# A change to a kernel

A Trainium2 kernel in raw Bass for eight cores. Each change is traced through the code before it is run; then its result is given, and at the end why.

## The inputs

From the reference program:

~~~python
kernel_name = 'mk_xattn_ffn_d2_seqx_r8_b441b2'
~~~

The reference program's inputs, by name, type and shape, before any split over the cores:

~~~text
x: float32 [16, 64, 512]
ctx_4096: float32 [16, 64, 512]
pos_BxS2: int32 [16, 64]
mask_BxSxS2_ik0: int32 [16, 64, 64]
L0_xattn_Wq: float32 [512, 4096]
L0_xattn_Wk: float32 [512, 1024]
L0_xattn_Wv: float32 [512, 1024]
L0_xattn_Wo: float32 [4096, 512]
L0_ffn_w_gate: float32 [256, 512]
L0_ffn_s_wgate: float32 [256]
L0_ffn_w_up: float32 [256, 512]
L0_ffn_s_wup: float32 [256]
L0_ffn_w_down: float32 [512, 256]
L0_ffn_s_wdown: float32 [512]
L0_ffn_inv_gate: float32 [512]
L0_ffn_inv_up: float32 [512]
L0_ffn_inv_inter: float32 [256]
L1_xattn_Wq: float32 [1536, 512]
L1_xattn_Wk: float32 [384, 512]
L1_xattn_Wv: float32 [384, 512]
L1_xattn_Wo: float32 [512, 1536]
L1_ffn_gate: float32 [8, 16]
L1_ffn_kernel: float32 [512, 512]
L1_ffn_bias: float32 [512]
L1_ffn_lora_A: float32 [16, 32, 512]
L1_ffn_lora_B: float32 [16, 512, 32]
L1_ffn_lora_A_shared: float32 [32, 512]
L1_ffn_lora_B_shared: float32 [512, 32]
~~~

## The kernel

This version passes the check below. Parts that the changes do not touch are left out, as marked.

~~~python
from contextlib import ExitStack
import concourse.bass as bass
from concourse import mybir
P = 128
F32 = mybir.dt.float32
F32R = mybir.dt.float32r
BF16 = mybir.dt.bfloat16
I32 = mybir.dt.int32
U32 = mybir.dt.uint32
ALU = mybir.AluOpType
ACT = mybir.ActivationFunctionType
AX = mybir.AxisListType.X
CORES = 8
B, S, E = 16, 64, 512
NB = B // CORES
KE = E // P
MAX_POS = 512
EPS = 1e-5
QMAX = 127.0
ROUND = 12582912.0
LIMIT = 10.0
INTER = 256
NLORA, RANK = 16, 32
HIDDEN = -1e18
D0, G0 = 128, 8
D1, G1 = 96, 4
HPG = 4
SCALE0, SCALE1 = float(D0) ** -0.5, float(D1) ** -0.5
THIRDS = 3
OUT_PARTS = 2
WARM_FIRST, WARM_X = 14, 5
WARM_STEP = 4
GROUPS = G0 + G1
RAW_SLOTS, RING_SLOTS = 9, 3
UNITS_SPLIT = (0, 1, 2, 3, 4, 5)
CHUNKS = [("K0", P, KE, E)]
OUT_LAG = 3
SIDE = ["V0", "K1", "V1"] + [f"o{_g}" for _g in range(G0)]
# ... lines 39 to 45 left out
NAMES = [c[0] for c in CHUNKS]
SHAPE = {c[0]: c[1:] for c in CHUNKS}
WHOLE = ["K0", "V0", "q0", "q1", "K1", "q2", "V1"] + [_n for _g in range(OUT_LAG, G0) for _n in (f"q{_g}", f"o{_g - OUT_LAG}") if _n not in [f"o{_u}" for _u in UNITS_SPLIT]]
WHOLE += [f"o{_u}" for _u in range(G0 - OUT_LAG, G0) if _u not in UNITS_SPLIT] + [f"r{_g}" for _g in range(G1)] + [f"p{_g}" for _g in range(G1)] + ["KN"]
KEPT = ["KX", "VX"]
RAWS = [n for n in NAMES if n not in KEPT]
SPLIT = [f"o{_u}" for _u in UNITS_SPLIT] + ["GU", "DN"]
FOLDED = ["A", "B"]
PARTS = [(n, h) for n in SPLIT for h in range(2)]
KEYS_QUERIES = ["K0", "q0", "q1", "K1"] + [f"q{g}" for g in range(2, G0)]
PROJ = [n for n in WHOLE if n[0] in "KVq" and n != "KN"] + ["KX", "VX", "KL", "r0", "VL", "r1", "r2", "r3"]
TURNS = ["KX", "inter", "x2", "KL", "r0", "r1", "r2", "r3", "x3"]
ROTATED = KEYS_QUERIES
STAGED = KEYS_QUERIES + ["KX", "KL", "r0", "r1", "r2", "r3"]
ROW_PARTS = [("inv_gate", E), ("inv_up", E), ("inv_inter", INTER), ("s_gate_up", 2 * INTER), ("s_down", E), ("bias", E)]
# ... lines 61 to 66 left out
def need(eng, sem, value):
    if value > 0:
        eng.wait_ge(sem, value)
def build(nc, x, ctxT, pos, mask, table, rows, gcol, eye32, las, lbs, w, out):
    with ExitStack() as ctx:
        def sb(name, shape, dt=F32):
            return ctx.enter_context(nc.sbuf_tensor(name, shape, dt))
        def sem(name):
            return ctx.enter_context(nc.semaphore(name))
        def bank(name, n=1):
            return ctx.enter_context(nc.psum_tensor(name, [P, n, 512], F32))
# ... lines 78 to 82 left out
        x_f = sb("x_f", [P, KE, P])
        xres = sb("xres", [P, E])
        xn = sb("xn", [P, E])
# ... lines 86 to 91 left out
        sines = sb("sines", [P, 2, 512])
        qT = sb("qT", [P, 2, 512])
        kT = sb("kT", [P, 1024])
        v = sb("v", [P, 1024])
        sm = sb("sm", [P, 2, 512])
        at_h = sb("at_h", [P, 2, HPG, P], F32R)
        at_l = sb("at_l", [P, 2, HPG, P], F32R)
        pT = sb("pT", [P, 512])
        iq_int = sb("iq_int", [P, INTER], F32R)
        at = sb("at", [P, 2, HPG, P])
        q_int = sb("q_int", [P, 2, KE, P], F32R)
        ae = sb("ae", [P, KE, 2 * RANK])
        be = sb("be", [2 * RANK, E])
        ax = sb("ax", [2 * RANK, P])
        gates = sb("gates", [P, NLORA * RANK // P])
        eyes = sb("eyes", [P, RANK])
        row = {n: sb(f"row_{n}", [P, k]) for n, k in ROW_PARTS}
        stats = sb("stats", [P, 2, 6])
        mv = sb("mv", [P, 2])
        veps = sb("veps", [P, 1])
        rstd = sb("rstd", [P, 1])
        eager = sb("eager", [P, 1])
        mhalf = sb("mhalf", [P, 1])
# ... lines 115 to 120 left out
        amax = sb("amax", [P, 3])
        qscale = sb("qscale", [P, 3])
        rscale = sb("rscale", [P, 3])
# ... lines 124 to 126 left out
        ps_p = bank("ps_p")[:, 0, :]
        ps_a = bank("ps_a", 2)
        ps_y = bank("ps_y")[:, 0, :]
        raw_loaded = [[sem(f"raw_loaded{i}_{h}") for h in range(2)] for i in range(RAW_SLOTS)]
        k0_loaded = [sem(f"k0_loaded{k}") for k in range(KE)]
        kept_loaded = [[sem(f"kept_loaded{i}_{h}") for h in range(2)] for i in range(len(KEPT))]
        s = {n: sem(n) for n in [
            "ctx_loaded", "x_loaded", "pos_loaded", "mask_loaded", "rope_loaded", "lora_loaded", "stored",
            "raw_used", "down_used", "w_scaled", "w_hi", "w_lo",
            "ident_zero", "ident_ready", "mhalf_set", "pos_step", "mask_ready", "rope_turned", "rope_ready", "x0_turned", "x_copied",
            "x_copied_act", "proj_ready", "proj_taken0", "proj_taken1", "rotated", "x_half", "turn_ready", "turn_taken",
            "scores", "scores_taken", "rowmax", "negmax", "exps", "rinv", "probs", "probsT", "pT_taken",
            "attn", "at_lo", "ring_used", "at_taken", "at_taken_dve", "x_added", "ln_stats", "ln_aggr", "ln_veps", "ln_rstd", "x_normed",
            "weighted", "folded", "fold_mm", "fold_taken", "ax", "ax_copied", "x_biased", "y_final", "out_ready"]}
        f = {n: sem(f"ffn_{n}") for n in [
            "xb", "xs_gate", "xs_up", "amax", "scale", "rscale", "q_gate", "q_up", "qT_gate", "qT_up",
            "qT_gate_ok", "qT_up_ok", "gate_mm", "up_mm", "residual", "gate", "gate_s", "up", "sigmoid", "inter", "clipped", "xs_inter", "iq", "down"]}
        r_loaded = {n: sem(f"{n}_loaded") for n, _ in ROW_PARTS}
        taken = [s["proj_taken0"], s["proj_taken1"]]
        gate_xs, up_xs = sm[:, 0, :], sm[:, 1, :]
        xb = xn[:, 0:E // 2].bitcast(BF16)
        g_out, u_out = sines[:, 0, 0:INTER], sines[:, 0, INTER:2 * INTER]
        e_out, i_out = sines[:, 1, 0:INTER], sines[:, 1, INTER:2 * INTER]
        gs_out = xn[:, E // 2:E]
        inter_b = mask_add[:, 0:INTER // 2].bitcast(BF16)
        iqT_int = iq_int[:, :].rearrange("p (k n) -> p k n", k=INTER // P)
        k0T = kT[:, :].rearrange("p (g n) -> p g n", g=G0)
        k1T = kT[:, :].rearrange("p (g c n) -> p g c n", g=G1, c=2)
        def v1(t):
            return t[:, 0:NB * G1 * D1].rearrange("p (b n) -> p b n", b=NB)
        def raw_view(name):
            rows_, blocks, cols = SHAPE[name]
            at = kept[:, KEPT.index(name), :] if name in KEPT else raw[:, RAWS.index(name) % RAW_SLOTS, :]
            return at[0:rows_, 0:blocks * cols].rearrange("p (k n) -> p k n", k=blocks)
        def parts(name):
            rows_, blocks, cols = SHAPE[name]
            both = (t[0:rows_, SPLIT.index(name) % RING_SLOTS, 0:blocks * cols] for t in (ring_h, ring_l))
            return tuple(t.rearrange("p (k n) -> p k n", k=blocks) for t in both)
        def half(view, h):
            n = (view.shape[1] + 1) // 2
            return view[:, 0:n, :] if h == 0 else view[:, n:, :]
        def halves_done(name, h):
            return 2 * SPLIT.index(name) + h + 1
        def split_done(eng, name):
            eng.wait_ge(s["w_lo"], halves_done(name, 1))
        def proj(name, cols=512):
            return ps_proj[:, PROJ.index(name) % 2, 0:cols]
        def proj_free(eng, name):
            n = PROJ.index(name)
            need(eng, taken[n % 2], n // 2)
        def proj_ready(name):
            if name in WHOLE:
                return s["raw_used"], WHOLE.index(name) + 1
            return s["proj_ready"], ["KX", "VX", "KL", "VL"].index(name) + 1
        def proj_out(name):
            n = PROJ.index(name)
            return taken[n % 2], n // 2 + 1
        def staged_at(name):
            return staged[:, STAGED.index(name) % 2, :]
# ... lines 186 to 193 left out
        def scores_bank(u):
            return proj(f"r{G1 - 2}") if u == GROUPS - 1 else ps_s
        def x_halves():
            return [t[:, 0:E // 2].rearrange("p (k n) -> p k n", k=KE // 2) for t in (ps_t, ps_a[:, 1, :])]
        def gate_halves():
            return [t[:, 0:E // 2].rearrange("p (k n) -> p k n", k=KE // 2) for t in (ps_p, ps_s)]
        def out_parts(other=ps_y):
            n = E // OUT_PARTS
            return [(ps[:, 0:n], slice(n * i, n * i + n)) for i, ps in enumerate([ps_s, other])]
        def factor_A():
            return ps_t[:, 0:KE * RANK].rearrange("p (k n) -> p k n", k=KE)
# ... lines 205 to 220 left out
        def loaded(name, h):
            if name in KEPT:
                return kept_loaded[KEPT.index(name)][h], 16
            n = RAWS.index(name)
            return raw_loaded[n % RAW_SLOTS][h], 16 * (n // RAW_SLOTS + (n % RAW_SLOTS != 0))
        @block.sync
        def _(sp):
            sp.dma_start(pos_raw[:, :], pos).then_inc(s["pos_loaded"], 16)
            sp.dma_start(ctx_f[:, :, :], ctxT).then_inc(s["ctx_loaded"], 16)
            for k in range(KE):
                sp.dma_start(raw_view("K0")[:, k, :], w["K0"][:, k, :]).then_inc(k0_loaded[k], 16)
            sp.dma_start(xres[:, :], x).then_inc(s["x_loaded"], 16)
            for h in range(2):
                sp.dma_start(mask_raw[64 * h:64 * h + 64, :], mask).then_inc(s["mask_loaded"], 16)
            for name in NAMES[1:]:
                load_weight(sp, name)
                for part in {"GU": ["s_down"], "VX": ["inv_gate", "inv_up", "inv_inter", "s_gate_up"], "p3": ["bias"]}.get(name, []):
                    at, n = row_at(part)
                    sp.dma_start(row[part][:, :], rows[at:at + n].partition_broadcast(P)).then_inc(r_loaded[part], 16)
                if name == "B":
                    for dst, src in [(gates[:, :], gcol), (eyes[:, :], eye32), (be[RANK:2 * RANK, :], lbs),
                                     (ae[:, :, RANK:2 * RANK], las.rearrange("p (k n) -> p k n", k=KE))]:
                        sp.dma_start(dst, src).then_inc(s["lora_loaded"], 16)
            for n, (_, cc) in enumerate(out_parts()):
                sp.wait_ge(s["out_ready"], n + 1)
                sp.dma_start(out[:, cc], xres[:, cc]).then_inc(s["stored"], 16)
            sp.wait_ge(s["stored"], 16 * OUT_PARTS)
        def pe_whole(pe, job, name, src, which=(0, 1)):
            w_ = raw_view(name)
            n = SHAPE[name][2]
            for h in which:
                if h == 0:
                    proj_free(pe, job)
                pe.wait_ge(*loaded(name, h))
                for k in (2 * h, 2 * h + 1):
                    last = pe.matmul(proj(job, n), src[:, k, :], w_[:, k, :], start=k == 0, stop=k == KE - 1)
            if 1 in which:
                last.then_inc(s["raw_used"] if job in WHOLE else s["proj_ready"], 1)
        def pe_heads(pe, name, src, heads=range(HPG)):
            w_ = raw_view(name)
            for i in heads:
                for k in range(KE):
                    if i == 0 and k == 0:
                        proj_free(pe, name)
                    if i == 0 and name == "K0":
                        pe.wait_ge(k0_loaded[k], 16)
                    elif i == 0 and k % (KE // 2) == 0:
                        pe.wait_ge(*loaded(name, k // (KE // 2)))
                    last = pe.matmul(proj(name)[:, i * P:i * P + P], w_[:, k, i * P:i * P + P], src[:, k, :],
                                     start=k == 0, stop=k == KE - 1)
            if HPG - 1 in heads:
                last.then_inc(s["raw_used"], 1)
        def pe_turn(pe, name, pieces):
            n = TURNS.index(name)
            need(pe, s["turn_taken"], n)
            pe.wait_ge(s["ident_ready"], 1)
            for i, src in enumerate(pieces):
                last = pe.transpose(ps_t[0:src.shape[1], i * P:i * P + P], src, ident[:, :])
            last.then_inc(s["turn_ready"], 1)
        def pe_turn_staged(pe, name, dim):
            pe.wait_ge(*proj_out(name))
            pe_turn(pe, name, [staged_at(name)[:, i * dim:i * dim + dim] for i in range(4)])
        def pe_turn_x(pe, name, n):
            if name != "x0":
                need(pe, s["turn_taken"], TURNS.index(name))
            pe.wait_ge(s["ident_ready"], 1)
            for h, ps in enumerate(x_halves()):
                pe.wait_ge(s["x_normed"], 2 * (n - 1) + h + 1)
                for i in range(KE // 2):
                    k = KE // 2 * h + i
                    last = pe.transpose(ps[:, i, :], xn[:, k * P:k * P + P], ident[:, :])
                last.then_inc(s["x0_turned"] if name == "x0" else s["turn_ready"] if h else s["x_half"], 1)
        def x_copied(eng, n, h):
            if n == 1:
                eng.wait_ge(s["x_copied_act"], h + 1)
            else:
                eng.wait_ge(*((s["x_copied_act"], n + 1) if h else (s["x_copied"], n - 1)))
        def pe_scores(pe, u):
            if u < G0:
# ... lines 300 to 337 left out
        def out_weights(u):
            return f"o{u}" if u < G0 else f"p{u - G0}"
        def pe_output(pe, u, blocks=range(HPG)):
            name = out_weights(u)
            n = SHAPE[name][1]
            pe.wait_ge(s["at_taken"], u + 1)
            need(pe, s["at_taken_dve"], u - G0 + 1)
            if u in UNITS_SPLIT:
                wh, wl = parts(name)
                for k in blocks:
                    pe.wait_ge(s["w_lo"], halves_done(name, k // 2))
                    pe.matmul(ps_y, at_h[:, u % 2, k, :], wh[:, k, :], start=False, stop=False)
                    pe.matmul(ps_y, at_h[:, u % 2, k, :], wl[:, k, :], start=False, stop=False)
                pe.wait_ge(s["at_lo"], UNITS_SPLIT.index(u) + 1)
                for k in blocks:
                    last = pe.matmul(ps_y, at_l[:, u % 2, k, :], wh[:, k, :], start=False, stop=u == G0 - 1 and k == n - 1)
                if n - 1 in blocks:
                    last.then_inc(s["ring_used"], 1)
                return
            for k in blocks:
                if k >= n:
                    continue
                if k % 2 == 0:
                    pe.wait_ge(*loaded(name, k // 2))
                last = pe.matmul(ps_y, at[:, u % 2, k, :], raw_view(name)[:, k, :], start=False, stop=u in (G0 - 1, GROUPS - 1) and k == n - 1)
            if n - 1 in blocks:
                last.then_inc(s["raw_used"], 1)
# ... lines 365 to 369 left out
        def pe_fold(pe, name):
            n = FOLDED.index(name)
            if n == 0:
                pe.wait_ge(s["lora_loaded"], 64)
                pe.wait_ge(s["turn_taken"], TURNS.index("r3") + 1)
            need(pe, s["fold_taken"], n)
            pe.wait_ge(s["folded"], n + 1)
            if n:
                last = pe.matmul(ps_t[0:RANK, :], eyes[:, :], raw_view(name)[:, 0, :], start=True, stop=True)
            else:
                for k in range(KE):
                    last = pe.matmul(ps_t[:, k * RANK:k * RANK + RANK], raw_view(name)[:, 0, k * P:k * P + P], eyes[:, :], start=True, stop=True)
            last.then_inc(s["fold_mm"], 1)
        def pe_gate_up(pe, m, high, low):
            cc = slice(INTER * m, INTER * m + INTER)
            for k in range(KE):
                if m == 0 and k % (KE // 2) == 0:
                    pe.wait_ge(f["qT_gate_ok"], k // (KE // 2) + 1)
                pe.matmul(ps_a[:, m, 0:INTER], q_int[:, m, k, :], high[:, k, cc], start=k == 0, stop=False)
                last = pe.matmul(ps_a[:, m, 0:INTER], q_int[:, m, k, :], low[:, k, cc], start=False, stop=k == KE - 1)
            return last
        def pe_warm(pe, n, ps=ps_p):
            for _ in range(n):
                pe.matmul(ps[:, 0:P], ident[:, :], ident[:, :], start=True, stop=True)
# ... lines 394 to 397 left out
        def pe_residual(pe):
            pe.matmul(ps_y, ident[:, :], xres[:, :], start=True, stop=False)
        @block.tensor
        def _(pe):
# ... lines 402 to 447 left out
            for h, ps in enumerate(gate_halves()):
                pe.wait_ge(f["q_gate"], h + 1)
                for i in range(KE // 2):
                    k = KE // 2 * h + i
                    last = pe.transpose(ps[:, i, :], gate_xs[:, k * P:k * P + P], ident[:, :])
                last.then_inc(f["qT_gate"], 1)
            pe.wait_ge(f["q_up"], 1)
            for k in range(KE):
                last = pe.transpose(ps_t[:, k * P:k * P + P], up_xs[:, k * P:k * P + P], ident[:, :])
            last.then_inc(f["qT_up"], 1)
            pe_gate_up(pe, 0, gu_h, gu_l).then_inc(f["gate_mm"], 1)
            pe.wait_ge(f["qT_up_ok"], 1)
            pe_gate_up(pe, 1, gu_h, gu_l).then_inc(f["up_mm"], 1)
            pe_whole(pe, "VX", "VX", ctx_f)
            pe.wait_ge(f["iq"], 1)
            pe_turn(pe, "inter", [gate_xs[:, k * P:k * P + P] for k in range(INTER // P)])
            dn_h, dn_l = parts("DN")
            split_done(pe, "DN")
            pe.wait_ge(s["turn_taken"], TURNS.index("inter") + 1)
            for n, (dst, cc) in enumerate(out_parts(ps_p)):
                for k in range(INTER // P):
                    pe.matmul(dst, iqT_int[:, k, :], dn_h[:, k, cc], start=k == 0, stop=False)
                    last = pe.matmul(dst, iqT_int[:, k, :], dn_l[:, k, cc], start=False, stop=k == INTER // P - 1)
                last.then_inc(f["down"], 1)
            pe.wait_ge(s["x_added"], 2)
            pe_residual(pe)
            pe_turn_x(pe, "x2", 2)
            for name, w_name in (("KL", "KX"), ("r0", "r0")):
                for h in range(2):
                    x_copied(pe, 2, h)
                    pe_whole(pe, name, w_name, x_f, (h,))
            pe_turn_staged(pe, "KL", D1)
            pe_whole(pe, "VL", "VX", x_f, (0,))
            pe_turn_staged(pe, "r0", D1)
# ... lines 482 to 504 left out
            pe_attend(pe, G0 + 2)
            pe_output(pe, G0 + 1, (2,))
            pe_probsT(pe, G0 + 3)
            pe_output(pe, G0 + 2, (0, 1))
            pe_attend(pe, G0 + 3)
            pe_output(pe, G0 + 2, (2,))
            pe_fold(pe, "B")
            pe_output(pe, G0 + 3)
            pe.wait_ge(s["fold_taken"], 2)
            pe_turn_x(pe, "x3", 3)
            halves = out_parts()
            def adapt(k):
                return pe.matmul(ps_p[0:2 * RANK, 0:P], ae[:, k, :], x_f[:, k, :], start=k == 0, stop=k == KE - 1)
            def kernel(n, ks):
                dst, cc = halves[n]
                for k in ks:
                    if n == 0 and k % (KE // 2) == 0:
                        pe.wait_ge(*loaded("KN", k // (KE // 2)))
                    pe.matmul(dst, x_f[:, k, :], raw_view("KN")[:, k, cc], start=k == 0, stop=False)
            def lora_out(n):
                dst, cc = halves[n]
                pe.matmul(dst, ax[:, :], be[:, cc], start=False, stop=True).then_inc(s["y_final"], 1)
            x_copied(pe, 3, 0)
            adapt(0)
# ... lines 529 to 531 left out
            adapt(2)
            adapt(3).then_inc(s["ax"], 1)
            kernel(0, (2, 3))
            pe.wait_ge(s["ax_copied"], 1)
            lora_out(0)
            pe.wait_ge(s["x_biased"], 1)
            kernel(1, range(KE))
            lora_out(1)
        def act_hi(act, name, h):
            if name == "DN":
                act.wait_ge(s["w_scaled"], h + 1)
            else:
                act.wait_ge(*loaded(name, h))
            need(act, s["ring_used"], SPLIT.index(name) - RING_SLOTS + 1)
            act.activation(half(parts(name)[0], h), half(raw_view(name), h), ACT.Copy).then_inc(s["w_hi"], 1)
        def act_x_copy(act):
            for h, ps in enumerate(x_halves()):
                act.wait_ge(s["x0_turned"], h + 1)
                act.activation(x_f[:, KE // 2 * h:KE // 2 * h + KE // 2, :], ps, ACT.Copy).then_inc(s["x_copied_act"], 1)
        def act_x(act, name):
            act.wait_ge(s["turn_ready"], TURNS.index(name) + 1)
            act.activation(x_f[:, KE // 2:KE, :], x_halves()[1], ACT.Copy).then_inc(s["x_copied_act"], 1)
        def act_v0(act, i):
            act.wait_ge(*proj_ready(f"V{i}"))
            act.activation(v[:, 512 * i:512 * i + 512], proj(f"V{i}"), ACT.Copy).then_inc(taken[PROJ.index(f"V{i}") % 2], 1)
        def act_qT(act, u):
            name, dim = f"r{u - G0}", D1
            act.wait_ge(s["turn_ready"], TURNS.index(name) + 1)
            need(act, s["scores"], u - 1)
            act.activation(qT[0:dim, u % 2, :].rearrange("p (b h q) -> p h b q", b=NB, h=HPG),
                           ps_t[0:dim, :].rearrange("p (h b q) -> p h b q", b=NB, h=HPG), ACT.Copy).then_inc(s["turn_taken"], 1)
        def act_exp(act, u, which=range(4)):
            need(act, s["rinv"], u - 1)
# ... lines 565 to 568 left out
            for i in which:
                dst = sm[:, u % 2, i * n:i * n + n]
                act.activation(dst, dst if u < G0 else scores_bank(u)[:, i * n:i * n + n], ACT.Exp, bias=negmax[:, u % 2, i:i + 1],
                               scale=1.0 if u < G0 else SCALE1, accum_out=sums[:, u % 2, i:i + 1]).then_inc(s["exps"], 1)
        def act_pT(act, u):
            n = 256 if u < G0 else 512
            act.wait_ge(s["probsT"], u + 1)
            need(act, s["attn"], u)
            act.activation(pT[:, 0:n], ps_p[:, 0:n], ACT.Copy).then_inc(s["pT_taken"], 1)
        def attn_ends(u, b):
            if u < G0:
# ... lines 580 to 587 left out
        def attn_free(eng, u):
            if u - 2 in UNITS_SPLIT:
                eng.wait_ge(s["ring_used"], UNITS_SPLIT.index(u - 2) + 1)
            elif u >= 2:
                eng.wait_ge(s["raw_used"], WHOLE.index(out_weights(u - 2)) + 1)
        def act_attn(act, u):
            act.wait_ge(s["attn"], u + 1)
            attn_free(act, u)
            for dst, src in attn_ends(u, 0):
                last = act.activation(dst, src, ACT.Copy)
            last.then_inc(s["at_taken"], 1)
        def act_k1T(act, name, src):
            act.wait_ge(s["turn_ready"], TURNS.index(name) + 1)
            act.wait_ge(s["scores"], G0)
            act.activation(k1T[0:D1, :, src, :], ps_t[0:D1, :].rearrange("p (g n) -> p g n", g=G1), ACT.Copy)\
               .then_inc(s["turn_taken"], 1)
        def v1_ends(job, src, tile):
            return [(v1(tile)[S * src:S * src + S, b, :], proj(job, G1 * D1)[S * b:S * b + S, :], rstd[S * b:S * b + S, :])
                    for b in range(NB)]
        def act_v1(act, job, src):
            act.wait_ge(*proj_ready(job))
            act.wait_ge(s["attn"], G0)
            if job == "VL":
                act.wait_ge(s["ln_rstd"], 3)
            for dst, ps, scale in v1_ends(job, src, v):
                last = act.activation(dst, ps, ACT.Copy, scale=scale if job == "VL" else 1.0)
            last.then_inc(taken[PROJ.index(job) % 2], 1)
        def act_keys(act, name):
            act.wait_ge(*proj_ready(name))
            staged_free(act, name)
            if name == "KL":
                act.wait_ge(s["ln_rstd"], 3)
            act.activation(staged_at(name)[:, 0:G1 * D1], proj(name, G1 * D1), ACT.Copy, scale=rstd[:, :] if name == "KL" else 1.0)\
               .then_inc(taken[PROJ.index(name) % 2], 1)
        @block.scalar
        def _(act):
            act.wait_ge(s["rope_turned"], 1)
            act.activation(ropeT[:, :, :], ps_s[:, 0:2 * P].rearrange("p (c n) -> p c n", c=2), ACT.Copy).then_inc(s["rope_ready"], 1)
            act_x_copy(act)
            act_v0(act, 0)
# ... lines 628 to 638 left out
            act_exp(act, G0 - 1)
            act_attn(act, G0 - 2)
            for h in range(2):
                act_hi(act, "GU", h)
            act_pT(act, G0 - 1)
            act_attn(act, G0 - 1)
            for h in range(2):
                act_hi(act, "DN", h)
            act.activation(eager[:, :], mhalf[:, :], ACT.Sigmoid)
            act_keys(act, "KX")
            act_k1T(act, "KX", 0)
            act.wait_ge(f["xb"], 2)
            act.activation(xres[:, :], ps_y, ACT.Copy).then_inc(f["residual"], 1)
            act.wait_ge(f["rscale"], 1)
            act.activation(up_xs, up_xs, ACT.Copy, scale=rscale[:, 1:2], bias=ROUND).then_inc(f["q_up"], 1)
            for h, ps in enumerate(gate_halves()):
                act.wait_ge(f["qT_gate"], h + 1)
                act.activation(q_int[:, 0, KE // 2 * h:KE // 2 * h + KE // 2, :], ps, ACT.Copy, bias=-ROUND).then_inc(f["qT_gate_ok"], 1)
            act.wait_ge(f["gate"], 1)
            act.activation(e_out, g_out, ACT.Sigmoid).then_inc(f["sigmoid"], 1)
            act.activation(eager[:, :], mhalf[:, :], ACT.Exp)
            act.wait_ge(s["turn_ready"], TURNS.index("inter") + 1)
            act.activation(iqT_int, ps_t[:, 0:INTER].rearrange("p (k n) -> p k n", k=INTER // P), ACT.Copy, bias=-ROUND)\
               .then_inc(s["turn_taken"], 1)
            act_v1(act, "VX", 0)
            act_x(act, "x2")
            act_keys(act, "KL")
            act_k1T(act, "KL", 1)
            act_qT(act, G0)
            act_v1(act, "VL", 1)
            act_exp(act, G0)
            act_qT(act, G0 + 1)
            act_pT(act, G0)
            act_qT(act, G0 + 2)
            act_exp(act, G0 + 1)
# ... lines 674 to 679 left out
            act_pT(act, G0 + 2)
            act_exp(act, G0 + 3, (2, 3))
            act_attn(act, G0 + 2)
            act.wait_ge(s["fold_mm"], 1)
            act.activation(ae[:, :, 0:RANK], factor_A(), ACT.Copy).then_inc(s["fold_taken"], 1)
            act_pT(act, G0 + 3)
            act_attn(act, G0 + 3)
            act.wait_ge(s["fold_mm"], 2)
            act.activation(be[0:RANK, :], ps_t[0:RANK, :], ACT.Copy).then_inc(s["fold_taken"], 1)
            act_x(act, "x3")
            act.wait_ge(s["ax"], 1)
            act.activation(ax[:, :], ps_p[0:2 * RANK, 0:P], ACT.Copy).then_inc(s["ax_copied"], 1)
        def sub_lo(eng, dst, src, hi):
            return eng.tensor_tensor(dst, src, hi.bitcast(F32), ALU.subtract)
        def half_lo(eng, name, h):
            eng.wait_ge(s["w_hi"], halves_done(name, h))
            ph, pl = parts(name)
            return sub_lo(eng, half(pl, h), half(raw_view(name), h), half(ph, h))
        def dve_lo(dve, name, *which):
            for h in which:
                half_lo(dve, name, h).then_inc(s["w_lo"], 1)
        def dve_norm(dve, n, beside=()):
            src = ps_y if n in (2, 4) else xres
            if n == 3:
                dve.wait_ge(s["ln_stats"], 4)
                dve.bn_aggr(mv[:, :], stats[:, :, :]).then_inc(s["ln_aggr"], 1)
            else:
                dve.bn_stats(stats[:, 0, :], src[:, :]).then_inc(s["ln_stats"], 1)
                dve.wait_ge(s["ln_stats"], {1: 1, 2: 2, 4: 5}[n])
                dve.bn_aggr(mv[:, :], stats[:, 0, :]).then_inc(s["ln_aggr"], 1)
            dve.wait_ge(s["ln_aggr"], n)
            halves = [slice(E // 2 * h, E // 2 * h + E // 2) for h in range(2)]
            if n >= 3:
                for cc in halves:
                    dve.tensor_scalar(xn[:, cc], src[:, cc], mv[:, 0:1], None, ALU.subtract).then_inc(s["x_normed"], 1)
            dve.tensor_scalar(veps[:, :], mv[:, 1:2], EPS, None, ALU.add).then_inc(s["ln_veps"], 1)
            for work in beside:
                work()
            if n >= 3:
                return
            dve.wait_ge(s["ln_rstd"], n)
            for cc in halves:
                dst = xb if n == 2 else xn
                dve.tensor_scalar(dst[:, cc], src[:, cc], mv[:, 0:1], rstd[:, :], ALU.subtract, ALU.mult)\
                   .then_inc(f["xb"] if n == 2 else s["x_normed"], 1)
        def dve_x_copy(dve, name, n):
            dve.wait_ge(s["x_half"], n)
            dve.tensor_copy(x_f[:, 0:KE // 2, :], x_halves()[0]).then_inc(s["x_copied"], 1)
            dve.wait_ge(s["x_copied_act"], 2 + n)
            dve.wait_ge(s["x_copied"], n)
            dve.engine_nop().then_inc(s["turn_taken"], 1)
        def heads(ap):
            return ap.rearrange("p (h n) -> p h n", h=HPG)
        def dve_rope(dve, name):
            n = STAGED.index(name)
            half_d = D0 // 2
            if name == "K0":
                dve.wait_ge(s["rope_ready"], 1)
            dve.wait_ge(*proj_ready(name))
            staged_free(dve, name)
            dve.tensor_tensor(heads(staged_at(name)), heads(proj(name)), ropeT[:, 0, :].unsqueeze(1).to_broadcast([P, HPG, P]), ALU.mult)
            for i in range(2):
                to, of = slice(half_d * i, half_d * i + half_d), slice(half_d - half_d * i, D0 - half_d * i)
                last = dve.tensor_tensor(heads(sines[to, n % 2, :]), heads(proj(name)[of, :]),
                                         ropeT[to, 1, :].unsqueeze(1).to_broadcast([half_d, HPG, P]), ALU.mult)
            last.then_inc(taken[PROJ.index(name) % 2], 1)
        def dve_mask(dve):
            dve.wait_ge(s["mask_loaded"], 32)
            dve.tensor_scalar(mask_add[:, :], mask_raw[:, :], 0.0, HIDDEN, ALU.is_equal, ALU.mult).then_inc(s["mask_ready"], 1)
            dve.wait_ge(s["mask_ready"], 1)
        def dve_max(dve, u):
            dve.wait_ge(s["scores"], u + 1)
# ... lines 752 to 761 left out
            if u >= G0:
                dve.wait_ge(s["rowmax"], u + 1)
                dve.tensor_scalar(negmax[:, u % 2, :], negmax[:, u % 2, :], SCALE1, None, ALU.mult).then_inc(s["negmax"], 1)
        def dve_rinv(dve, u):
            dve.wait_ge(s["exps"], 4 * (u + 1))
            need(dve, s["probs"], u - 1)
            dve.reciprocal(rinv[:, u % 2, :], sums[:, u % 2, :]).then_inc(s["rinv"], 1)
        def dve_rows_lo(dve, u):
            dve.wait_ge(s["at_taken"], u + 1)
            lo, hi = (t[:, u % 2, :, :].rearrange("p h (b q) -> p b h q", b=NB) for t in (at_l, at_h))
            sub_lo(dve, lo, ps_a[:, :, 0:256].rearrange("p b (h q) -> p b h q", h=HPG), hi).then_inc(s["at_lo"], 1)
        def dve_attn(dve, u):
            dve.wait_ge(s["attn"], u + 1)
            attn_free(dve, u)
            for dst, src in attn_ends(u, 1):
                last = dve.tensor_copy(dst, src)
            last.then_inc(s["at_taken_dve"], 1)
        def dve_query(dve, i):
            name = f"r{i}"
            dve.wait_ge(*proj_ready(name))
            dve.wait_ge(s["ln_rstd"], 3)
            staged_free(dve, name)
            dve.tensor_scalar(staged_at(name)[:, 0:HPG * D1], proj(name, HPG * D1), rstd[:, :], None, ALU.mult)\
               .then_inc(taken[PROJ.index(name) % 2], 1)
        def dve_position(dve):
            dve.wait_ge(s["pos_loaded"], 16)
            dve.tensor_copy(pos_f[:, 0:1], pos_raw[:, :]).then_inc(s["pos_step"], 1)
            dve.wait_ge(s["pos_step"], 1)
            dve.tensor_scalar(pos_f[:, 1:2], pos_f[:, 0:1], 0.0, float(MAX_POS), ALU.is_lt, ALU.mult).then_inc(s["pos_step"], 1)
            dve.wait_ge(s["pos_step"], 2)
            dve.tensor_tensor(pos_f[:, 0:1], pos_f[:, 0:1], pos_f[:, 1:2], ALU.add).then_inc(s["pos_step"], 1)
            dve.wait_ge(s["pos_step"], 3)
            dve.tensor_scalar(pos_at[:, :], pos_f[:, 0:1], 0.0, float(MAX_POS - 1), ALU.max, ALU.min).then_inc(s["pos_step"], 1)
        def dve_scales(dve, at, n):
            dve.wait_ge(f["amax"], at.stop)
            dve.tensor_scalar(qscale[:, at], amax[:, at], 1.0 / QMAX, 1e-8, ALU.mult, ALU.max).then_inc(f["scale"], 1)
            dve.wait_ge(f["scale"], n)
            dve.reciprocal(rscale[:, at], qscale[:, at]).then_inc(f["rscale"], 1)
            dve.wait_ge(f["rscale"], n)
        def dve_feed_forward(dve):
            dve.wait_ge(f["xb"], 2)
            dve.wait_ge(r_loaded["inv_gate"], 16)
            dve.tensor_tensor(gate_xs, xb, row["inv_gate"][:, :], ALU.mult).then_inc(f["xs_gate"], 1)
            dve.wait_ge(f["xs_gate"], 1)
            dve.tensor_reduce(amax[:, 0:1], gate_xs, AX, ALU.max, apply_absolute_value=True).then_inc(f["amax"], 1)
            dve.wait_ge(f["xs_up"], 2)
            dve.tensor_reduce(amax[:, 1:2], up_xs, AX, ALU.max, apply_absolute_value=True).then_inc(f["amax"], 1)
            dve_scales(dve, slice(0, 2), 1)
            for h in range(2):
                v = gate_xs[:, E // 2 * h:E // 2 * h + E // 2]
                dve.tensor_scalar(v, v, rscale[:, 0:1], ROUND, ALU.mult, ALU.add).then_inc(f["q_gate"], 1)
            dve.wait_ge(f["qT_up"], 1)
            dve.tensor_scalar(q_int[:, 1, :, :], ps_t.rearrange("p (k n) -> p k n", k=KE), -ROUND, None, ALU.add).then_inc(f["qT_up_ok"], 1)
            dve.wait_ge(f["gate_mm"], 1)
            dve.wait_ge(r_loaded["s_gate_up"], 16)
            dve.scalar_tensor_tensor(g_out, ps_a[:, 0, 0:INTER], qscale[:, 0:1], row["s_gate_up"][:, 0:INTER], ALU.mult, ALU.mult).then_inc(f["gate"], 1)
            dve.wait_ge(f["gate"], 1)
            dve.tensor_tensor(gs_out, g_out, row["s_gate_up"][:, INTER:2 * INTER], ALU.mult).then_inc(f["gate_s"], 1)
            dve.wait_ge(f["up_mm"], 1)
            dve.wait_ge(f["gate_s"], 1)
            dve.scalar_tensor_tensor(u_out, ps_a[:, 1, 0:INTER], qscale[:, 1:2], gs_out, ALU.mult, ALU.mult).then_inc(f["up"], 1)
            dve.wait_ge(f["up"], 1)
            dve.wait_ge(f["sigmoid"], 1)
            dve.tensor_tensor(i_out, u_out, e_out, ALU.mult).then_inc(f["inter"], 1)
            dve.wait_ge(f["inter"], 1)
            dve.tensor_scalar(inter_b, i_out, LIMIT, -LIMIT, ALU.min, ALU.max).then_inc(f["clipped"], 1)
            dve.wait_ge(f["clipped"], 1)
            xi = gate_xs[:, 0:INTER]
            dve.wait_ge(f["qT_gate"], 2)
            dve.wait_ge(r_loaded["inv_inter"], 16)
            dve.tensor_tensor(xi, inter_b, row["inv_inter"][:, :], ALU.mult).then_inc(f["xs_inter"], 1)
            dve.wait_ge(f["xs_inter"], 1)
            dve.tensor_reduce(amax[:, 2:3], xi, AX, ALU.max, apply_absolute_value=True).then_inc(f["amax"], 1)
            dve_scales(dve, slice(2, 3), 2)
            dve.tensor_scalar(xi, xi, rscale[:, 2:3], ROUND, ALU.mult, ALU.add).then_inc(f["iq"], 1)
            dve.wait_ge(f["residual"], 1)
            for n, (src, cc) in enumerate(out_parts(ps_p)):
                dve.wait_ge(f["down"], n + 1)
                dve.scalar_tensor_tensor(xres[:, cc], src, qscale[:, 2:3], xres[:, cc], ALU.mult, ALU.add).then_inc(s["x_added"], 1)
                dve.wait_ge(s["x_added"], n + 1)
                dve.bn_stats(stats[:, n, :], xres[:, cc]).then_inc(s["ln_stats"], 1)
        @block.vector
        def _(dve):
            dve.memset(mhalf[:, :], -0.5).then_inc(s["mhalf_set"], 1)
            dve_position(dve)
            dve.wait_ge(s["x_loaded"], 16)
            dve_norm(dve, 1, [lambda: dve_mask(dve)])
            dve_rope(dve, "K0")
            dve_rope(dve, "q0")
            dve_rope(dve, "q1")
            dve_max(dve, 0)
            dve_rope(dve, "K1")
            dve_rinv(dve, 0)
            for i in range(2, G0):
                dve_max(dve, i - 1)
                dve_rope(dve, f"q{i}")
                dve_rinv(dve, i - 1)
                dve_rows_lo(dve, i - 2)
                dve_lo(dve, f"o{i - 2}", 0)
                if i == G0 - 1:
                    dve_max(dve, i)
                dve_lo(dve, f"o{i - 2}", 1)
            dve_rinv(dve, G0 - 1)
            dve_lo(dve, "GU", 0, 1)
            dve_lo(dve, "DN", 0, 1)
            dve.wait_ge(*((s["ring_used"], G0) if G0 - 1 in UNITS_SPLIT else (s["raw_used"], WHOLE.index("o7") + 1)))
            dve_norm(dve, 2)
            dve_feed_forward(dve)
            dve_norm(dve, 3)
            dve_x_copy(dve, "x2", 1)
            dve_query(dve, 0)
            dve_max(dve, G0)
            dve_query(dve, 1)
            dve_rinv(dve, G0)
            dve_query(dve, 2)
            dve_max(dve, G0 + 1)
            dve_rinv(dve, G0 + 1)
            dve_attn(dve, G0)
            dve_query(dve, 3)
            dve_max(dve, G0 + 2)
            dve_rinv(dve, G0 + 2)
            dve_max(dve, G0 + 3)
            dve_attn(dve, G0 + 1)
            dve_rinv(dve, G0 + 3)
            dve_attn(dve, G0 + 2)
            dve_attn(dve, G0 + 3)
            dve.wait_ge(s["raw_used"], WHOLE.index("p3") + 1)
            dve_norm(dve, 4)
            dve_x_copy(dve, "x3", 2)
            dve.wait_ge(r_loaded["bias"], 16)
            dve.tensor_tensor(xres[:, :], ps_y, row["bias"][:, :], ALU.add).then_inc(s["x_biased"], 1)
            dve.wait_ge(s["x_biased"], 1)
            dve.wait_ge(s["ln_rstd"], 4)
            for n, (src, cc) in enumerate(out_parts()):
                dve.wait_ge(s["y_final"], n + 1)
                dve.scalar_tensor_tensor(xres[:, cc], src, rstd[:, :], xres[:, cc], ALU.mult, ALU.add).then_inc(s["out_ready"], 1)
        def pool_root(pool, n):
            pool.wait_ge(s["ln_veps"], n)
            pool.tensor_tensor(rstd[:, :], veps[:, :], mhalf[:, :], ALU.pow).then_inc(s["ln_rstd"], 1)
# ... lines 901 to 913 left out
        def pool_scale(pool, name, h, scales):
            pool.wait_ge(r_loaded["s_down"], 16)
            pool.wait_ge(*loaded(name, h))
            v = half(raw_view(name), h)
            pool.tensor_tensor(v, v, scales[:, :].unsqueeze(1).to_broadcast([P, v.shape[1], v.shape[2]]), ALU.mult).then_inc(s["w_scaled"], 1)
        def pool_weigh(pool, name, c):
            pool.wait_ge(s["lora_loaded"], 64)
            pool.wait_ge(*loaded(name, c // (KE // 2)))
            t = raw_view(name)[:, c, :]
            pool.tensor_scalar(t, t, gates[:, c:c + 1], None, ALU.mult).then_inc(s["weighted"], 1)
        def pool_sum(pool, name):
            n = FOLDED.index(name)
# ... lines 926 to 931 left out
        def pool_probs(pool, u):
            n = S if u < G0 else P
            pool.wait_ge(s["rinv"], u + 1)
            v = sm[:, u % 2, 0:4 * n].rearrange("p (a n) -> p a n", a=4)
            pool.tensor_tensor(v, v, rinv[:, u % 2, :].unsqueeze(2).to_broadcast([P, 4, n]), ALU.mult).then_inc(s["probs"], 1)
        @block.gpsimd
        def _(pool):
            pool.memset(ident[:, :], 0.0).then_inc(s["ident_zero"], 1)
            pool.wait_ge(s["ident_zero"], 1)
            pool.affine_select(out=ident[:, :], in_=ident[:, :], compare_op=ALU.not_equal, fill=1.0, base=0,
                               pattern=[[-1, P]], channel_multiplier=1).then_inc(s["ident_ready"], 1)
            pool.wait_ge(s["pos_step"], 4)
            pool.indirect_dma_start(out=rope[:, :], out_offset=None, in_=table,
                                    in_offset=bass.IndirectOffsetOnAxis(ap=pos_at[:, :], axis=0)).then_inc(s["rope_loaded"], 16)
            pool.wait_ge(s["mhalf_set"], 1)
            pool_root(pool, 1)
            for name in ("K0", "q0", "q1", "K1"):
                pool_rotate(pool, name)
            pool_probs(pool, 0)
            for i in range(2, G0):
                pool_rotate(pool, f"q{i}")
                pool_probs(pool, i - 1)
            pool_probs(pool, G0 - 1)
            for h in range(2):
                pool_scale(pool, "DN", h, row["s_down"])
            pool_root(pool, 2)
            for h in range(2):
                cc = slice(E // 2 * h, E // 2 * h + E // 2)
                pool.wait_ge(f["xb"], h + 1)
                pool.wait_ge(r_loaded["inv_up"], 16)
                pool.tensor_tensor(up_xs[:, cc], xb[:, cc], row["inv_up"][:, cc], ALU.mult).then_inc(f["xs_up"], 1)
            pool_root(pool, 3)
            for c in range(KE):
                pool_weigh(pool, "A", c)
            pool_sum(pool, "A")
            pool_probs(pool, G0)
            pool_weigh(pool, "B", 0)
            pool_weigh(pool, "B", 1)
            pool_probs(pool, G0 + 1)
            pool_weigh(pool, "B", 2)
            pool_weigh(pool, "B", 3)
            pool_probs(pool, G0 + 2)
            pool_probs(pool, G0 + 3)
            pool_sum(pool, "B")
            pool_root(pool, 4)
def kernel(x, ctx_4096, pos_BxS2, mask_BxSxS2_ik0, L0_xattn_Wq, L0_xattn_Wk, L0_xattn_Wv, L0_xattn_Wo, L0_ffn_w_gate,
# ... lines 978 to 984 left out
    def blocks(m):
        return a(m).reshape(-1, P, a(m).shape[1]).transpose(1, 0, 2)
# ... lines 987 to 1006 left out
    shared = {f"w_{n}": weights[n] for n in NAMES} | {
# ... lines 1008 to 1010 left out
        "eye32": np.tile(np.eye(RANK, dtype=np.float32), (P // RANK, 1)),
# ... lines 1012 to 1016 left out
    for core in range(CORES):
# ... lines 1018 to 1027 left out
    ap = {k: nc.dram_tensor(k, v.shape, mybir.dt.from_np(v.dtype), kind="ExternalInput").ap() for k, v in in_maps[0].items()}
    out = nc.dram_tensor("out", (P, E), F32, kind="ExternalOutput").ap()
# ... lines 1030 to 1034 left out
~~~

## The check

Each version is built for the chip and then run in the instruction-level simulator with its race detector on. The run must end, and the outputs must be finite and agree with the reference within bounds. A version can fail by a data race, a semaphore race, a deadlock, NaN or inf, wrong values, a read of memory that it has not written, or a refusal by the build. The simulator fills memory that was never written with NaN and refuses most reads of bytes that still belong to an earlier tile. The race detector takes semaphore waits and drains, with what follows from them, as order. Queue order serves between TensorE's matmuls and transposes, except in the row-tile case below; on another engine it does not order a compute instruction's write after an earlier compute instruction's read, whatever the distance. It also counts as data races, when nothing orders them, two engines on one PSUM bank and 32-partition quadrant, reads included; two matmuls from different row tiles of one tiling mode into one bank and quadrant; and two Pool instructions in which different Q7 cores both read or both write the same 16 partitions, the cores being counted from each operand's start partition. A wait on an engine's compute instruction covers its earlier compute instructions. Most reads of SBUF or PSUM bytes last written under another tensor's name are refused, padding included.

## Change 1, to the kernel above

~~~diff
--- before.py
+++ after.py
@@ -22,6 +22,7 @@
 INTER = 256
 NLORA, RANK = 16, 32
 HIDDEN = -1e18
+LEFT, RIGHT = slice(0, E // 2), slice(E // 2, E)
 D0, G0 = 128, 8
 D1, G1 = 96, 4
 HPG = 4
@@ -101,8 +102,8 @@
         at = sb("at", [P, 2, HPG, P])
         q_int = sb("q_int", [P, 2, KE, P], F32R)
         ae = sb("ae", [P, KE, 2 * RANK])
-        be = sb("be", [2 * RANK, E])
-        ax = sb("ax", [2 * RANK, P])
+        be = sb("be", [P, E])
+        ax = sb("ax", [P, P])
         gates = sb("gates", [P, NLORA * RANK // P])
         eyes = sb("eyes", [P, RANK])
         row = {n: sb(f"row_{n}", [P, k]) for n, k in ROW_PARTS}
@@ -133,13 +134,13 @@
         s = {n: sem(n) for n in [
             "ctx_loaded", "x_loaded", "pos_loaded", "mask_loaded", "rope_loaded", "lora_loaded", "stored",
             "raw_used", "down_used", "w_scaled", "w_hi", "w_lo",
-            "ident_zero", "ident_ready", "mhalf_set", "pos_step", "mask_ready", "rope_turned", "rope_ready", "x0_turned", "x_copied",
+            "ident_zero", "pad_zero", "ident_ready", "mhalf_set", "pos_step", "mask_ready", "rope_turned", "rope_ready", "x0_turned", "x_copied",
             "x_copied_act", "proj_ready", "proj_taken0", "proj_taken1", "rotated", "x_half", "turn_ready", "turn_taken",
             "scores", "scores_taken", "rowmax", "negmax", "exps", "rinv", "probs", "probsT", "pT_taken",
-            "attn", "at_lo", "ring_used", "at_taken", "at_taken_dve", "x_added", "ln_stats", "ln_aggr", "ln_veps", "ln_rstd", "x_normed",
+            "attn", "at_lo", "ring_used", "at_taken", "at_taken_dve", "x_added", "ln_stats", "ln_aggr", "ln_veps", "ln_rstd", "x_normed", "x_centred",
             "weighted", "folded", "fold_mm", "fold_taken", "ax", "ax_copied", "x_biased", "y_final", "out_ready"]}
         f = {n: sem(f"ffn_{n}") for n in [
-            "xb", "xs_gate", "xs_up", "amax", "scale", "rscale", "q_gate", "q_up", "qT_gate", "qT_up",
+            "centred", "xb", "xb_act", "xs_gate", "xs_up", "amax", "scale", "rscale", "q_gate", "q_up", "qT_gate", "qT_up",
             "qT_gate_ok", "qT_up_ok", "gate_mm", "up_mm", "residual", "gate", "gate_s", "up", "sigmoid", "inter", "clipped", "xs_inter", "iq", "down"]}
         r_loaded = {n: sem(f"{n}_loaded") for n, _ in ROW_PARTS}
         taken = [s["proj_taken0"], s["proj_taken1"]]
@@ -148,6 +149,7 @@
         g_out, u_out = sines[:, 0, 0:INTER], sines[:, 0, INTER:2 * INTER]
         e_out, i_out = sines[:, 1, 0:INTER], sines[:, 1, INTER:2 * INTER]
         gs_out = xn[:, E // 2:E]
+        centred = sines[:, 1, :]
         inter_b = mask_add[:, 0:INTER // 2].bitcast(BF16)
         iqT_int = iq_int[:, :].rearrange("p (k n) -> p k n", k=INTER // P)
         k0T = kT[:, :].rearrange("p (g n) -> p g n", g=G0)
@@ -258,13 +260,19 @@
                 last.then_inc(s["raw_used"] if job in WHOLE else s["proj_ready"], 1)
         def pe_heads(pe, name, src, heads=range(HPG)):
             w_ = raw_view(name)
+            if name == "K0":
+                for k in range(KE):
+                    pe.wait_ge(k0_loaded[k], 16)
+                    for i in heads:
+                        last = pe.matmul(proj(name)[:, i * P:i * P + P], w_[:, k, i * P:i * P + P], src[:, k, :],
+                                         start=k == 0 and i == 0, stop=k == KE - 1 and i == HPG - 1)
+                last.then_inc(s["raw_used"], 1)
+                return
             for i in heads:
                 for k in range(KE):
                     if i == 0 and k == 0:
                         proj_free(pe, name)
-                    if i == 0 and name == "K0":
-                        pe.wait_ge(k0_loaded[k], 16)
-                    elif i == 0 and k % (KE // 2) == 0:
+                    if i == 0 and k % (KE // 2) == 0:
                         pe.wait_ge(*loaded(name, k // (KE // 2)))
                     last = pe.matmul(proj(name)[:, i * P:i * P + P], w_[:, k, i * P:i * P + P], src[:, k, :],
                                      start=k == 0, stop=k == KE - 1)
@@ -285,7 +293,10 @@
                 need(pe, s["turn_taken"], TURNS.index(name))
             pe.wait_ge(s["ident_ready"], 1)
             for h, ps in enumerate(x_halves()):
-                pe.wait_ge(s["x_normed"], 2 * (n - 1) + h + 1)
+                if name == "x0":
+                    pe.wait_ge(s["x_normed"], h + 1)
+                else:
+                    pe.wait_ge(*((s["x_centred"], n - 1) if h else (s["x_normed"], n + 1)))
                 for i in range(KE // 2):
                     k = KE // 2 * h + i
                     last = pe.transpose(ps[:, i, :], xn[:, k * P:k * P + P], ident[:, :])
@@ -459,16 +470,19 @@
             pe.wait_ge(f["qT_up_ok"], 1)
             pe_gate_up(pe, 1, gu_h, gu_l).then_inc(f["up_mm"], 1)
             pe_whole(pe, "VX", "VX", ctx_f)
+            pe_warm(pe, 2)
             pe.wait_ge(f["iq"], 1)
             pe_turn(pe, "inter", [gate_xs[:, k * P:k * P + P] for k in range(INTER // P)])
             dn_h, dn_l = parts("DN")
             split_done(pe, "DN")
+            pe_warm(pe, 2)
             pe.wait_ge(s["turn_taken"], TURNS.index("inter") + 1)
             for n, (dst, cc) in enumerate(out_parts(ps_p)):
                 for k in range(INTER // P):
                     pe.matmul(dst, iqT_int[:, k, :], dn_h[:, k, cc], start=k == 0, stop=False)
                     last = pe.matmul(dst, iqT_int[:, k, :], dn_l[:, k, cc], start=False, stop=k == INTER // P - 1)
                 last.then_inc(f["down"], 1)
+            pe_warm(pe, 4, ps_a[:, 0, :])
             pe.wait_ge(s["x_added"], 2)
             pe_residual(pe)
             pe_turn_x(pe, "x2", 2)
@@ -511,6 +525,8 @@
             pe_fold(pe, "B")
             pe_output(pe, G0 + 3)
             pe.wait_ge(s["fold_taken"], 2)
+            pe.wait_ge(s["pad_zero"], 2)
+            pe.wait_ge(s["lora_loaded"], 64)
             pe_turn_x(pe, "x3", 3)
             halves = out_parts()
             def adapt(k):
@@ -550,7 +566,10 @@
                 act.activation(x_f[:, KE // 2 * h:KE // 2 * h + KE // 2, :], ps, ACT.Copy).then_inc(s["x_copied_act"], 1)
         def act_x(act, name):
             act.wait_ge(s["turn_ready"], TURNS.index(name) + 1)
-            act.activation(x_f[:, KE // 2:KE, :], x_halves()[1], ACT.Copy).then_inc(s["x_copied_act"], 1)
+            act.activation(x_f[:, KE // 2:KE, :], x_halves()[1], ACT.Copy, scale=-1.0).then_inc(s["x_copied_act"], 1)
+        def act_centre(act, n, src):
+            act.wait_ge(s["ln_aggr"], n)
+            act.activation(xn[:, RIGHT], src[:, RIGHT], ACT.Identity, bias=mv[:, 0:1], scale=-1.0).then_inc(s["x_centred"], 1)
         def act_v0(act, i):
             act.wait_ge(*proj_ready(f"V{i}"))
             act.activation(v[:, 512 * i:512 * i + 512], proj(f"V{i}"), ACT.Copy).then_inc(taken[PROJ.index(f"V{i}") % 2], 1)
@@ -645,9 +664,11 @@
             for h in range(2):
                 act_hi(act, "DN", h)
             act.activation(eager[:, :], mhalf[:, :], ACT.Sigmoid)
+            act.wait_ge(f["centred"], 1)
+            act.wait_ge(s["ln_rstd"], 2)
+            act.activation(xb[:, RIGHT], centred[:, RIGHT], ACT.Copy, scale=rstd[:, :]).then_inc(f["xb_act"], 1)
             act_keys(act, "KX")
             act_k1T(act, "KX", 0)
-            act.wait_ge(f["xb"], 2)
             act.activation(xres[:, :], ps_y, ACT.Copy).then_inc(f["residual"], 1)
             act.wait_ge(f["rscale"], 1)
             act.activation(up_xs, up_xs, ACT.Copy, scale=rscale[:, 1:2], bias=ROUND).then_inc(f["q_up"], 1)
@@ -661,6 +682,7 @@
             act.activation(iqT_int, ps_t[:, 0:INTER].rearrange("p (k n) -> p k n", k=INTER // P), ACT.Copy, bias=-ROUND)\
                .then_inc(s["turn_taken"], 1)
             act_v1(act, "VX", 0)
+            act_centre(act, 3, xres)
             act_x(act, "x2")
             act_keys(act, "KL")
             act_k1T(act, "KL", 1)
@@ -686,9 +708,10 @@
             act_attn(act, G0 + 3)
             act.wait_ge(s["fold_mm"], 2)
             act.activation(be[0:RANK, :], ps_t[0:RANK, :], ACT.Copy).then_inc(s["fold_taken"], 1)
+            act_centre(act, 4, ps_y)
             act_x(act, "x3")
             act.wait_ge(s["ax"], 1)
-            act.activation(ax[:, :], ps_p[0:2 * RANK, 0:P], ACT.Copy).then_inc(s["ax_copied"], 1)
+            act.activation(ax[0:2 * RANK, :], ps_p[0:2 * RANK, 0:P], ACT.Copy).then_inc(s["ax_copied"], 1)
         def sub_lo(eng, dst, src, hi):
             return eng.tensor_tensor(dst, src, hi.bitcast(F32), ALU.subtract)
         def half_lo(eng, name, h):
@@ -708,20 +731,22 @@
                 dve.wait_ge(s["ln_stats"], {1: 1, 2: 2, 4: 5}[n])
                 dve.bn_aggr(mv[:, :], stats[:, 0, :]).then_inc(s["ln_aggr"], 1)
             dve.wait_ge(s["ln_aggr"], n)
-            halves = [slice(E // 2 * h, E // 2 * h + E // 2) for h in range(2)]
             if n >= 3:
-                for cc in halves:
-                    dve.tensor_scalar(xn[:, cc], src[:, cc], mv[:, 0:1], None, ALU.subtract).then_inc(s["x_normed"], 1)
+                dve.tensor_scalar(xn[:, LEFT], src[:, LEFT], mv[:, 0:1], None, ALU.subtract).then_inc(s["x_normed"], 1)
             dve.tensor_scalar(veps[:, :], mv[:, 1:2], EPS, None, ALU.add).then_inc(s["ln_veps"], 1)
             for work in beside:
                 work()
             if n >= 3:
                 return
+            if n == 2:
+                dve.tensor_scalar(centred, src[:, :], mv[:, 0:1], None, ALU.subtract).then_inc(f["centred"], 1)
+                dve.wait_ge(f["centred"], 1)
+                dve.wait_ge(s["ln_rstd"], 2)
+                dve.tensor_scalar(xb[:, LEFT], centred[:, LEFT], rstd[:, :], None, ALU.mult).then_inc(f["xb"], 1)
+                return
             dve.wait_ge(s["ln_rstd"], n)
-            for cc in halves:
-                dst = xb if n == 2 else xn
-                dve.tensor_scalar(dst[:, cc], src[:, cc], mv[:, 0:1], rstd[:, :], ALU.subtract, ALU.mult)\
-                   .then_inc(f["xb"] if n == 2 else s["x_normed"], 1)
+            for cc in (LEFT, RIGHT):
+                dve.tensor_scalar(xn[:, cc], src[:, cc], mv[:, 0:1], rstd[:, :], ALU.subtract, ALU.mult).then_inc(s["x_normed"], 1)
         def dve_x_copy(dve, name, n):
             dve.wait_ge(s["x_half"], n)
             dve.tensor_copy(x_f[:, 0:KE // 2, :], x_halves()[0]).then_inc(s["x_copied"], 1)
@@ -799,7 +824,8 @@
             dve.reciprocal(rscale[:, at], qscale[:, at]).then_inc(f["rscale"], 1)
             dve.wait_ge(f["rscale"], n)
         def dve_feed_forward(dve):
-            dve.wait_ge(f["xb"], 2)
+            dve.wait_ge(f["xb"], 1)
+            dve.wait_ge(f["xb_act"], 1)
             dve.wait_ge(r_loaded["inv_gate"], 16)
             dve.tensor_tensor(gate_xs, xb, row["inv_gate"][:, :], ALU.mult).then_inc(f["xs_gate"], 1)
             dve.wait_ge(f["xs_gate"], 1)
@@ -844,6 +870,8 @@
         def _(dve):
             dve.memset(mhalf[:, :], -0.5).then_inc(s["mhalf_set"], 1)
             dve_position(dve)
+            for padded in (be, ax):
+                dve.memset(padded[2 * RANK:P, :], 0.0).then_inc(s["pad_zero"], 1)
             dve.wait_ge(s["x_loaded"], 16)
             dve_norm(dve, 1, [lambda: dve_mask(dve)])
             dve_rope(dve, "K0")
@@ -955,9 +983,8 @@
             for h in range(2):
                 pool_scale(pool, "DN", h, row["s_down"])
             pool_root(pool, 2)
-            for h in range(2):
-                cc = slice(E // 2 * h, E // 2 * h + E // 2)
-                pool.wait_ge(f["xb"], h + 1)
+            for cc, done in ((LEFT, f["xb"]), (RIGHT, f["xb_act"])):
+                pool.wait_ge(done, 1)
                 pool.wait_ge(r_loaded["inv_up"], 16)
                 pool.tensor_tensor(up_xs[:, cc], xb[:, cc], row["inv_up"][:, cc], ALU.mult).then_inc(f["xs_up"], 1)
             pool_root(pool, 3)
~~~

### Trace

1. Hunks in order.
 - Constants LEFT = 0:256 and RIGHT = 256:512.
 - `be` goes from [64,512] to [128,512]; `ax` from [64,128] to [128,128].
 - New semaphores: `pad_zero`, `x_centred`, ffn `centred` and `xb_act`.
 - `centred` aliases `sines[:, 1, :]`.
 - `pe_heads` for K0 runs k outside and heads inside, with one start and one stop.
 - `pe_turn_x` has new waits on `x_normed` and `x_centred`.
 - Warm matmuls: 2 and 2 on `ps_p`, 4 on `ps_a[:, 0, :]`.
 - PE waits on `pad_zero` 2 and `lora_loaded` 64 before x3.
 - `act_x` scales by -1; new `act_centre` writes `xn[:, RIGHT]`.
 - ScalarE writes `xb[:, RIGHT]` before KX, and its wait on `xb` 2 goes.
 - ScalarE centres at n=3 (`xres`) and n=4 (`ps_y`); the `ax` copy is cut to rows 0:64.
 - `dve_norm`, `dve_feed_forward`, the DVE memsets and the Pool `up_xs` loop change to match.

2. Padding. `dve.memset(padded[2 * RANK:P, :], 0.0)` writes rows 64..127 of both tensors. Rows 0..31 of `be` come from the ScalarE fold copy, rows 32..63 from the lbs DMA, and `ax` rows 0..63 from `ax_copied`. `lora_out` reads all 128 rows. PE waits on `pad_zero` 2, `lora_loaded` 64, `fold_taken` 2 and `ax_copied` 1, so every row is written and ordered. The zero rows add nothing. Growth is at most 2.5 KiB per partition if small tensors were not already reserved, and a [64,N] tensor already takes its bytes on all partitions, so there is none.

3. K0. Does a single start spoil four column groups? With k=0, i=0 the start clears the bank's bits and writes columns 0:128. With k=0, i=1..3 the bits are clear, so those columns are overwritten; with k=1..3 every group adds. The Trainium skill's PSUM page gives exactly this as a working idiom: `first_mm` only on the first matmul, with disjoint columns. At k=3, i=3 the stop falls on the last. The dropped `proj_free` had n=0, and `need` does nothing at 0. Each k waits on `k0_loaded[k]`. `raw_used` still gains 1. Correct, provided the unseen call passes all heads.

4. Warm matmuls. The `ps_p` warms after VX follow the PE waits on `qT_gate_ok` 1 and 2, so ScalarE has finished reading that bank. The next real write there starts afresh with DN. For the four on `ps_a` bank 0, the DVE reader is the `g_out` instruction. PE waited on `iq` 1, a later DVE instruction, which covers it. The `ps_a` bank 1 is untouched by them.

5. Norm 2. DVE writes `centred` over sines slot 1. Last use of that slot is q7 (STAGED index 9, odd), read by Pool's rotation. Is that read finished? DVE's `dve_max` for unit 7 waits on `scores` 8, which depends on the rotated q7 as far as the printed code shows; `pool_rotate` and `pe_scores` are partly left out. DVE then waits on `centred` 1 and `ln_rstd` 2 and writes `xb` LEFT; ScalarE waits on the same two and writes `xb` RIGHT. These are bf16 halves of `xn[:, 0:256]`, disjoint in bytes.

6. Consumers. DVE waits on `xb` 1 and `xb_act` 1; Pool waits on each for its half. `pool_root(3)` overwrites `rstd` only after both. ScalarE's `e_out` overwrites columns 0:256 of `centred` after `gate` 1, beyond DVE's read; DVE's `i_out` overwrites 256:512 after `sigmoid`, beyond ScalarE's read. The residual copy from `ps_y` formerly waited on `xb` 2; now `centred` 1 already puts it after DVE's whole-bank read of `ps_y`. At n=2 only one engine reads that bank at a time.

7. Is there a cycle from ScalarE now waiting on `centred` before `act_keys(act, "KX")`? DVE reaches `centred` after `raw_used` for o7. Whether PE turns KX before the o7 output lies in left-out lines, so this cannot be settled. The order seems natural with o7 first, but nothing printed shows it.

8. Signs and counts. `act_centre` computes -x + mean; transposing and copying with scale -1 gives x - mean. `x_normed` is 2 after norm 1, 3 after norm 3, 4 after norm 4. x2 waits on 3 and `x_centred` 1; x3 waits on 4 and `x_centred` 2. All match.

9. Norm 3 with ScalarE. `act_centre(act, 3, xres)` waits on `ln_aggr` 3, which covers DVE's last `xres` write and its read of `gs_out` in `xn[:, 256:512]`. DVE reads `xres[:, LEFT]` beside it: both in SBUF, reads only. Later DVE overwrites `mv` at norm 4; it had waited on `x_copied_act` 3, issued after ScalarE's read of `mv`, so that is closed.

10. Norm 4. Here `src = ps_y if n in (2, 4) else xres`. `bank("ps_y")` is a single 2 KiB bank on 128 partitions. DVE: `bn_aggr(...)` raises `ln_aggr` to 4, then `dve.wait_ge(s["ln_aggr"], 4)`, then `dve.tensor_scalar(xn[:, LEFT], src[:, LEFT], ...)` reads `ps_y` columns 0:256. ScalarE: `act.wait_ge(s["ln_aggr"], 4)`, then `act.activation(xn[:, RIGHT], src[:, RIGHT], ...)` with `src` equal to `ps_y`, reading columns 256:512 of the same bank, all four quadrants.

11. Does anything order those two reads? The DVE read increments `x_normed`, which only PE waits on; ScalarE does not wait on PE before `act_centre`. The ScalarE read increments `x_centred`, also waited on only by PE, and DVE's first wait reachable from it is `x_half` in `dve_x_copy`, issued after its own read. ScalarE's preceding wait, `fold_mm` 2, lies before `ln_aggr` 4 and concerns `ps_t`. Both reads start from the same increment. The skill's PSUM page says that two engines on one bank and quadrant collide even when both only read, and that disjoint columns do not help. The check counts this pair.

12. The later `ps_y` read for `x_biased` follows `x_copied_act` 4, after ScalarE's read, so the offending pair is the one in step 10.

13. Weighing. The values would be right, the semaphore counts agree, and every new operand looks legal. The possible cycle of step 7 depends on unseen order, while the unordered pair on the `ps_y` bank is present on every schedule. The forecast is a data race of the PSUM bank kind, between DVE's and ScalarE's centring reads at the fourth norm.

Verdict before the run: it fails with a data race (chance of passing: 5 in 100).

### Result

The version failed with a data race.

~~~text
PsumBankConflict: PSUM bank conflict (core 0): Activation READ(ps_y) and the earlier DVE READ(ps_y) both use PSUM bank 7, partitions 0-31, and nothing orders them: the earlier instruction is DVE instruction #156 and engine Activation is only synchronized with DVE instructions through #155.
Prior Instruction I-1605 : DVE TensorScalarPtr wait:S[ln_aggr]>=4 out=[dt.float32@xn_set:[[512, 128], [1, 256]]] in=[dt.float32@ps_y_set:[[512, 128], [1, 256]], dt.float32@mv_set:[[2, 128], [1, 1]]] op0=AluOpType.subtract reverse0=False op1=AluOpType.bypass reverse1=False apply_transpose=False is_tensor_scalar_addr=False is_scalar_tensor_tensor=False is_tensor_tensor_scan=False negate_second_output=False  update:S[x_normed]++1
Current Instruction I-1268 : ACT Activation wait:S[ln_aggr]>=4 out=[dt.float32@xn_set+256:[[512, 128], [1, 256]]] in=[dt.float32@ps_y_set+256:[[512, 128], [1, 256]], dt.float32@mv_set:[[2, 128], [1, 1]], -1, 0] func=ActivationFunctionType.Identity  update:S[x_centred]++1
Prior Instruction Traceback:
  File 
~~~

## Trying a fix

Steps 10 and 11 found it: I-1605 is DVE's `xn[:, LEFT]` read of `ps_y` (DVE #156), I-1268 is `act_centre(act, 4, ps_y)`, synchronized only through #155, where `ln_aggr` reaches 4. Norm 3 reads SBUF, so only the fourth call needs a wait on DVE's read.

~~~diff
--- before.py
+++ after.py
@@ -709,4 +709,5 @@
             act.wait_ge(s["fold_mm"], 2)
             act.activation(be[0:RANK, :], ps_t[0:RANK, :], ACT.Copy).then_inc(s["fold_taken"], 1)
+            act.wait_ge(s["x_normed"], 4)
             act_centre(act, 4, ps_y)
             act_x(act, "x3")
~~~

`x_normed` counts 2, 3 and 4 after norms 1, 3 and 4, so 4 is reached only when DVE's `ps_y` read is done. DVE needs nothing from ScalarE between `ln_aggr` 4 and that increment, so no cycle arises. DVE's later `x_biased` read already follows `x_copied_act` 4. What remains is a fault hidden behind this one, in the padded `ax` and `be` product or the sign of x3; both look right on the printed lines. Chance of passing: 91 in 100.

The patched version passed the check.

The run confirms that ordering the two reads is enough for the check; the patched version was not run on a chip. The patch cures the fault, and both engines keep their halves. It gives up the overlap of the two centring reads at the fourth norm, and nothing else in the change. Letting DVE centre both halves there would be another place to mend: with `act_x` and PE's wait left as they are, the right half would still have to be the mean minus x and to raise `x_centred`, because `act_x` scales by -1 and PE waits on that count.

## Why change 1 failed

The deciding rule stands in the check and in the Trainium skill's PSUM page: two engines may not use one bank and quadrant together, reads against reads included. Before the change DVE centred both halves of `ps_y` itself, so no second engine read the bank there.

A chip would be harmed if the reads overlap, which their shared start makes likely: that page measured ScalarE and VectorE reads at disjoint columns raising `PSUM_COLLISION`, with mostly wrong data. This kernel was not run on one.

The trace in hindsight. The forecast was right, and steps 10 and 11 decided it.

Step 11 is false in a detail: "DVE's first wait reachable from it is `x_half`". `x_half` follows the h=0 transposes, for which PE waits on `x_normed` 4 and not on `x_centred`. The ScalarE read first reaches DVE through `x_copied_act` 4. That also comes after DVE's read, so the finding stands. The same step's "ScalarE does not wait on PE before `act_centre`" is too broad, since `fold_mm` 2 is such a wait; it precedes p3's output and orders neither read.

Step 7's possible cycle and step 5's reuse of sines slot 1 rested on left-out lines. The patched version keeps both arrangements and passed, which settles them for the check.

To carry over. When an elementwise pass over a PSUM tensor is split between ScalarE and VectorE, check that something orders the two reads whenever they share a bank and quadrant; disjoint columns do not help. A helper that is safe with an SBUF source needs this check again when it is called with a PSUM one.
